# Scale reduction and low-half split of the value matrices in a gated cross-attention and FFN kernel

A Trainium2 kernel in raw Bass, reviewed for correctness before it was run.

## The reference

~~~python
import numpy as np
import jax
import jax.numpy as jnp
def _softmax(x, axis=-1):
    return jax.nn.softmax(x, axis=axis)
def _gelu(x):
    return jax.nn.gelu(x, approximate=True)
def _silu(x):
    return jax.nn.silu(x)
def _sigmoid(x):
    return jax.nn.sigmoid(x)
def _layernorm(x, axis=-1, eps=1e-05):
    m = jnp.mean(x, axis=axis, keepdims=True)
    v = jnp.var(x, axis=axis, keepdims=True)
    return (x - m) / jnp.sqrt(v + eps)
def _scatter_add(tgt, idx, src, axis=0):
    return tgt.at[idx].add(src)
def _segment_sum(src, seg, n):
    return jax.ops.segment_sum(src, seg, n)
kernel_name = 'mk_flamingo_gated_d1_seqx_r4_45ca6b'
def setup_inputs(seed: int=0):
    np.random.seed(seed)
    _w = jnp.asarray
    def _rec_inputs():
        import jax
        import jax.numpy as jnp
        _rk = jax.random.key(seed)
        x = -0.0002928 + 1 * jax.random.normal(jax.random.fold_in(_rk, 1), (4, 512, 512), jnp.float32)
        _lenS = 512 - jax.random.randint(jax.random.fold_in(_rk, 7), (4,), 0, max(1, 512 // 4) + 1, jnp.int32)
        _lenS2 = 64 - jax.random.randint(jax.random.fold_in(_rk, 8), (4,), 0, max(1, 64 // 4) + 1, jnp.int32)
        _ctx_512P = jax.random.normal(jax.random.fold_in(_rk, 11), (4, 16, 128), jnp.float32)
        _ctx_512c = jax.random.dirichlet(jax.random.fold_in(_rk, 511), 0.3 * jnp.ones((16,), jnp.float32), (4, 64))
        _ctx_512t = jnp.einsum('bsk,bkd->bsd', _ctx_512c, _ctx_512P)
        _ctx_512t = _ctx_512t * jax.lax.rsqrt(jnp.mean(jnp.square(_ctx_512t)) + 1e-12) * 0.953939
        ctx_512 = 0.000227908 + 0.99994 * (_ctx_512t + 0.3 * jax.random.normal(jax.random.fold_in(_rk, 611), (4, 64, 128), jnp.float32))
        _g = jax.random.normal(jax.random.fold_in(_rk, 9001), (2, 1), jnp.float32)
        _g = jnp.sign(_g) * jnp.maximum(jnp.abs(_g), 1.0) + (_g == 0) * 1.0
        g_xattn = _g[0]
        g_ffn = _g[1]
        return (x, ctx_512, g_xattn, g_ffn)
    x, ctx_512, g_xattn, g_ffn = _rec_inputs()
    def _L0_xattn_setup():
        import jax, jax.numpy as jnp
        import numpy as np
        B, S, L = (2, 256, 256)
        DIM_Q, H, K, D_C, D_CQ, R = (512, 16, 128, 128, 384, 64)
        def _rope_tables(seq_len, dim, dtype):
            inv_freq = 1.0 / 10000.0 ** (jnp.arange(0, dim, 2, dtype=dtype) / dim)
            t = jnp.arange(seq_len, dtype=dtype)
            freqs = t[:, None] * inv_freq[None, :]
            sin = jnp.repeat(jnp.sin(freqs), 2, axis=-1)
            cos = jnp.repeat(jnp.cos(freqs), 2, axis=-1)
            return (sin, cos)
        def _rotate_half(x):
            h = x.shape[-1] // 2
            return jnp.concatenate([-x[..., h:], x[..., :h]], axis=-1)
        key = jax.random.key(seed)
        ks = jax.random.split(key, 8)
        s_in = 1.0 / np.sqrt(DIM_Q)
        s_k = 1.0 / np.sqrt(K)
        s_cq = 1.0 / np.sqrt(D_CQ)
        s_c = 1.0 / np.sqrt(D_C)
        return {'hidden_q': jax.random.normal(ks[0], (B, S, DIM_Q), jnp.float32), 'kv_c': jax.random.normal(ks[1], (B, L, D_C), jnp.float32), 'Wq': jax.random.normal(ks[2], (H * K, DIM_Q), jnp.float32) * s_in, 'w_kc_q': jax.random.normal(ks[3], (H, K, D_CQ), jnp.float32) * s_k, 'w_kc_kv': jax.random.normal(ks[4], (H, K, D_C), jnp.float32) * s_k, 'W_qr': jax.random.normal(ks[5], (H, D_CQ, R), jnp.float32) * s_cq / np.sqrt(R), 'W_kr': jax.random.normal(ks[6], (H, D_C, R), jnp.float32) * s_c, 'Wo': jax.random.normal(ks[7], (DIM_Q, H * K), jnp.float32) * s_k}
    _L0_xattn_all = _L0_xattn_setup()
    _L0_xattn_in = {k: v for k, v in _L0_xattn_all.items() if k in ('Wq', 'w_kc_q', 'w_kc_kv', 'W_qr', 'W_kr', 'Wo')}
    del _L0_xattn_all
    def _L0_ffn_setup():
        import jax, jax.numpy as jnp
        import numpy as np
        DIM = 512
        HID = 1408
        ZERO_POINT = 128.0
        def _qlinear(x, wq, scale):
            W = (wq.astype(jnp.float32) - ZERO_POINT) * scale[:, None]
            return jnp.einsum('bsd,hd->bsh', x, W)
        key = jax.random.key(seed)
        ks = jax.random.split(key, 7)
        B, S = (4, 512)
        sg = jax.random.uniform(ks[1], (HID,)) * (0.02 / np.sqrt(DIM)) + 0.0001
        su = jax.random.uniform(ks[3], (HID,)) * (0.02 / np.sqrt(DIM)) + 0.0001
        sd = jax.random.uniform(ks[5], (DIM,)) * (0.02 / np.sqrt(HID)) + 0.0001
        return {'x': jax.random.normal(ks[0], (B, S, DIM), dtype=jnp.float32), 'wq_gate': jax.random.randint(ks[2], (HID, DIM), 0, 64, dtype=jnp.int32), 's_gate': sg, 'wq_up': jax.random.randint(ks[4], (HID, DIM), 0, 64, dtype=jnp.int32), 's_up': su, 'wq_down': jax.random.randint(ks[6], (DIM, HID), 0, 64, dtype=jnp.int32), 's_down': sd}
    _L0_ffn_all = _L0_ffn_setup()
    _L0_ffn_in = {k: v for k, v in _L0_ffn_all.items() if k in ('wq_gate', 's_gate', 'wq_up', 's_up', 'wq_down', 's_down')}
    del _L0_ffn_all
    return {'x': x, 'ctx_512': ctx_512, 'g_xattn': g_xattn, 'g_ffn': g_ffn, 'L0_xattn_Wq': _L0_xattn_in['Wq'], 'L0_xattn_w_kc_q': _L0_xattn_in['w_kc_q'], 'L0_xattn_w_kc_kv': _L0_xattn_in['w_kc_kv'], 'L0_xattn_W_qr': _L0_xattn_in['W_qr'], 'L0_xattn_W_kr': _L0_xattn_in['W_kr'], 'L0_xattn_Wo': _L0_xattn_in['Wo'], 'L0_ffn_wq_gate': _L0_ffn_in['wq_gate'], 'L0_ffn_s_gate': _L0_ffn_in['s_gate'], 'L0_ffn_wq_up': _L0_ffn_in['wq_up'], 'L0_ffn_s_up': _L0_ffn_in['s_up'], 'L0_ffn_wq_down': _L0_ffn_in['wq_down'], 'L0_ffn_s_down': _L0_ffn_in['s_down']}
def reference(x, ctx_512, g_xattn, g_ffn, L0_xattn_Wq, L0_xattn_w_kc_q, L0_xattn_w_kc_kv, L0_xattn_W_qr, L0_xattn_W_kr, L0_xattn_Wo, L0_ffn_wq_gate, L0_ffn_s_gate, L0_ffn_wq_up, L0_ffn_s_up, L0_ffn_wq_down, L0_ffn_s_down):
    import jax
    import jax.numpy as jnp
    def _L0_xattn_ref(hidden_q, kv_c, Wq, w_kc_q, w_kc_kv, W_qr, W_kr, Wo):
        import jax, jax.numpy as jnp
        import numpy as np
        B, S, L = (2, 256, 256)
        DIM_Q, H, K, D_C, D_CQ, R = (512, 16, 128, 128, 384, 64)
        def _rope_tables(seq_len, dim, dtype):
            inv_freq = 1.0 / 10000.0 ** (jnp.arange(0, dim, 2, dtype=dtype) / dim)
            t = jnp.arange(seq_len, dtype=dtype)
            freqs = t[:, None] * inv_freq[None, :]
            sin = jnp.repeat(jnp.sin(freqs), 2, axis=-1)
            cos = jnp.repeat(jnp.cos(freqs), 2, axis=-1)
            return (sin, cos)
        def _rotate_half(x):
            h = x.shape[-1] // 2
            return jnp.concatenate([-x[..., h:], x[..., :h]], axis=-1)
        b, s, _ = hidden_q.shape
        l = kv_c.shape[1]
        q_hk = (hidden_q @ Wq.T).reshape(b, s, H, K)
        q_big = jnp.einsum('bshk,hkq->bshq', q_hk, w_kc_q)
        sin, cos = _rope_tables(l, D_C, kv_c.dtype)
        kv_rope = kv_c * cos[None] + _rotate_half(kv_c) * sin[None]
        q_r = jnp.einsum('bshq,hqr->bhsr', q_big, W_qr)
        k_r = jnp.einsum('bld,hdr->bhlr', kv_rope, W_kr)
        scores = jnp.einsum('bhsr,bhlr->bhsl', q_r, k_r)
        attn = jax.nn.softmax(scores, axis=-1)
        ctx_c = jnp.einsum('bhsl,bld->bhsd', attn, kv_rope)
        ctx_lat = jnp.einsum('bhsd,hkd->bshk', ctx_c, w_kc_kv)
        out = ctx_lat.reshape(b, s, H * K) @ Wo.T
        return out
    def _L0_ffn_ref(x, wq_gate, s_gate, wq_up, s_up, wq_down, s_down):
        import jax, jax.numpy as jnp
        import numpy as np
        DIM = 512
        HID = 1408
        ZERO_POINT = 128.0
        def _qlinear(x, wq, scale):
            W = (wq.astype(jnp.float32) - ZERO_POINT) * scale[:, None]
            return jnp.einsum('bsd,hd->bsh', x, W)
        gate = _qlinear(x, wq_gate, s_gate)
        gate = jax.nn.silu(gate)
        up = _qlinear(x, wq_up, s_up)
        return _qlinear(gate * up, wq_down, s_down)
    x = x + jnp.tanh(g_xattn[0]) * _L0_xattn_ref(_layernorm(x, axis=-1), ctx_512, L0_xattn_Wq, L0_xattn_w_kc_q, L0_xattn_w_kc_kv, L0_xattn_W_qr, L0_xattn_W_kr, L0_xattn_Wo)
    x = x + jnp.tanh(g_ffn[0]) * _L0_ffn_ref(_layernorm(x, axis=-1), L0_ffn_wq_gate, L0_ffn_s_gate, L0_ffn_wq_up, L0_ffn_s_up, L0_ffn_wq_down, L0_ffn_s_down)
    return x
_drawn_inputs = setup_inputs
def setup_inputs(seed=0):
    import zlib
    import numpy as np
    out = dict(_drawn_inputs(seed))
    spreads = {}
    factors = {'L0_ffn_s_gate': 4.84, 'L0_ffn_s_up': 5.788, 'L0_ffn_s_down': 4.833}
    for name, (base, spread) in spreads.items():
        noise = np.random.default_rng([zlib.crc32(name.encode()), seed]).standard_normal(out[name].shape)
        drawn = base * np.exp(spread * noise) if base else spread * noise
        out[name] = jnp.asarray(drawn.astype(out[name].dtype))
    for name, factor in factors.items():
        out[name] = (out[name] * factor).astype(out[name].dtype)
    return out
~~~

## The kernel before

This version failed with a data race:

~~~text
RaceCondition: Single-core race (core 0)
WRITE(v_region) without proper synchronization with prior op READ(v_region) which is PE instruction #87, but this WRITE is only synchronized with PE instructions through #84.
Prior Instruction I-1963 :  PE Matmult out=[dt.float32@psum_set+1536:[[4096, 64], [1, 512]]] in=[dt.float32@v_region_set+15360:[[16384, 128], [1, 512]], dt.float32@work_set+7872:[[8192, 128], [1, 64]]] start_tensor_calc=True stop_tensor_calc=True tile_size=(128, 64) tile_position=(0, 0) 
Current Instruction I-937 : DVE TensorScalarPtr wait:S[v_hi_ready]>=15 out=[dt.float16@v_region_set+30720:[[32768, 128], [1, 1024]]] in=[dt.float32@psum_set:[[4096, 128], [1, 1024]], dt.float32@sc_set+2:[[32, 128], [1, 1]], dt.float16@v_region_set+28672:[[32768, 128], [1, 1024]]] op0=AluOpType.mult reverse0=False op1=AluOpType.subtract reverse1=False apply_transpose=False is_tensor_scalar_addr=False is_scalar_tensor_tensor=True is_tensor_tensor_scan=False negate_second_output=False  update:S[v_lo_ready]++1
~~~

Parts that the change does not touch are left out, as marked.

~~~python
import concourse.bass as bass
from concourse import mybir
from contextlib import ExitStack
FP32 = mybir.dt.float32
FP16 = mybir.dt.float16
INT32 = mybir.dt.int32
ALU = mybir.AluOpType
ACT = mybir.ActivationFunctionType
AX = mybir.AxisListType
RMAX = bass.bass_isa.ReduceOp.max
P = 128
B, S, D = 4, 512, 512
H, L = 16, 64
DK = 128
DC = 128
CQ = 384
R = 64
HID = 1408
DCH = D // P
QCH = CQ // P
JCH = HID // P
TPB = S // P
NT = B * TPB
PAIRS = H // 2
BL = B * L
HL = H * L
EPS = 1e-5
ZERO_POINT = 128.0
X_SCALE = 256.0
P_SCALE = 4096.0
TOP = 32768.0
EXACT = 2048.0
TINY = 1e-30
DOWN_J = (3, 3, 3, 2)
PIECES = 3 * 4
HOLE = 3 * 1024
# ... lines 37 to 42 left out
def gated_block(nc, x_d, ctx_d, ctx_swapped_d, cos_d, sin_d, gx_d, gf_d, wq_d, wkcq_d, wkckv_d,
                wqr_d, wkr_d, wo_d, wg_d, wu_d, wd_d, sg_d, su_d, sd_d, out_d):
    ctx = ExitStack()
    with ctx:
        def sb(name, shape, dt):
            return ctx.enter_context(nc.sbuf_tensor(name, shape, dt))
        def sem(name):
            return ctx.enter_context(nc.semaphore(name))
        g_region = sb("g_region", [P, 2 * DCH * B * HL], FP16)
        v_region = sb("v_region", [P, PAIRS * 2 * B * D], FP16)
        x_res = sb("x_res", [P, NT, D], FP32)
        work = sb("work", [P, 8192], FP32)
# ... lines 55 to 72 left out
        row_inv = sb("row_inv", [P, 2, H], FP32)
        part_max = sb("part_max", [P, 20], FP32)
        tens_max = sb("tens_max", [P, 8], FP32)
        all_max = sb("all_max", [P, 8], FP32)
        ffn_max = sb("ffn_max", [P, PIECES], FP32)
# ... lines 78 to 80 left out
        g_all = g_region[:, :].rearrange("p (s c b n) -> p s c b n", s=2, c=DCH, b=B)
        v_all = v_region[:, :].rearrange("p (q s b n) -> p q s b n", q=PAIRS, s=2, b=B)
        g32 = g_region[:, :].bitcast(FP32)
        at = 0
# ... lines 85 to 103 left out
        u_t = work[:, 4096:8192]
        a1t = work[:, 4096:4096 + PAIRS * DK].rearrange("p (q k) -> p q k", q=PAIRS)
        pt = work[:, 4096:6144].bitcast(FP16).rearrange("p (i s q t) -> p i s q t", i=2, s=2, q=PAIRS)
        xn = [work[:, 6144 + i * D:6144 + (i + 1) * D] for i in range(2)]
        xt = work[:, 7168:8192].bitcast(FP16).rearrange("p (i s c t) -> p i s c t", i=2, s=2, c=DCH)
# ... lines 109 to 111 left out
        junk = g_region[:, 2 * at_end:2 * at_end + 4 * D]
        krt = spare[:, :].rearrange("p (q n) -> p q n", q=PAIRS)
        xn2 = [spare[:, i * D:(i + 1) * D] for i in range(TPB)]
        def hole(k):
# ... lines 116 to 132 left out
        psum = ctx.enter_context(nc.psum_tensor("psum", [P, 4096], FP32))
# ... lines 134 to 183 left out
        g_lo_ready = sem("g_lo_ready")
        v_filled = sem("v_filled")
        v_hi_ready = sem("v_hi_ready")
        v_lo_ready = sem("v_lo_ready")
# ... lines 188 to 237 left out
        SLOT_U = PAIRS // 4
        SLOT_V = SLOT_U + H // 4
        SLOT_A1 = SLOT_V + 2 * PAIRS
        SLOT_T2 = SLOT_A1 + 1
        SLOT_G = SLOT_T2 + H // 4
# ... lines 243 to 280 left out
            sp.wait_ge(big_ready, 1)
            again = sp.value_load(big[0:1, 0:1], min_val=0, max_val=1)
            with sp.If(again != 0):
                sp.wait_ge(piece_cast, PIECES)
                sp.wait_ge(piece_maxed, PIECES)
                for n in range(PIECES):
                    if n >= 2:
                        sp.wait_ge(piece_split, n - 1)
                    sp.dma_start(staged_again(n), ffn_src[n]).then_inc(piece_loaded[n % 2], 16)
            with sp.Fori(0, B) as b:
                for i in range(TPB):
                    sp.wait_ge(out_ready, b * TPB + i + 1)
                    sp.dma_start(out_d[:, bass.ds(b * TPB + i, 1), :], o_sb[i].rearrange("p (a n) -> p a n", a=1)) \
                        .then_inc(out_stored[i], 16)
            for i in range(TPB):
                sp.wait_ge(out_stored[i], 16 * (B + 1))
        @block.gpsimd
        def _(pool):
            nc.gpsimd.memset(ident[:, :], 0.0).then_inc(ident_zeroed, 1)
            pool.wait_ge(ident_zeroed, 1)
            nc.gpsimd.affine_select(out=ident[:, :], in_=ident[:, :], compare_op=ALU.not_equal, fill=1.0,
                                    base=0, pattern=[[-1, P]], channel_multiplier=1).then_inc(ident_ready, 1)
            for k in range(2):
                pool.wait_ge(tensor_max, 2 * k + 2)
                nc.gpsimd.partition_all_reduce(all_max[:, 2 * k:2 * k + 2], tens_max[:, 2 * k:2 * k + 2],
                                               P, RMAX).then_inc(max_shared, 1)
            def probabilities(i, m):
                pool.wait_ge(row_inv_ready, i + 1)
                nc.gpsimd.tensor_tensor(by_head(ex[m]), by_head(ex[m]),
                                        row_inv[:, m, :].unsqueeze(2).to_broadcast([P, H, L]), ALU.mult) \
                    .then_inc(probs_ready, 1)
            with pool.Fori(0, B - 1) as g:
                for k in range(TPB):
                    probabilities(g * TPB + k, k % 2)
            for k in range(TPB):
                for n in range(3 * k, 3 * k + 3):
                    pool.wait_ge(piece_loaded[n % 3], 16 * (n // 3 + 1))
                    nc.gpsimd.tensor_scalar(w_hi(n), staged(n), -ZERO_POINT, 1.0, ALU.add, ALU.mult) \
                        .then_inc(piece_cast, 1)
                    if n % 3 == 0:
                        probabilities((B - 1) * TPB + k, k % 2)
            pool.wait_ge(tensor_max, 6)
            nc.gpsimd.partition_all_reduce(all_max[:, 4:8], tens_max[:, 4:8], P, RMAX).then_inc(max_shared, 1)
            pool.wait_ge(big_ready, 1)
            again = pool.value_load(big[0:1, 0:1], min_val=0, max_val=1)
            with pool.If(again != 0):
                pool.wait_ge(attn_ready, NT)
                pool.wait_ge(piece_cast, PIECES)
                for n in range(PIECES):
                    w, k = piece_width(n), n // 4
                    pool.wait_ge(piece_loaded[n % 2], 16 * (PIECES // 3 + n // 2 + 1))
                    if n:
                        pool.wait_ge(piece_split, n)
                    nc.gpsimd.tensor_scalar(w_tmp[:, 0:w], staged_again(n), -ZERO_POINT, w_scale[:, k:k + 1],
                                            ALU.add, ALU.mult).then_inc(tmp_ready, 1)
                    pool.wait_ge(tmp_ready, n + 1)
                    nc.gpsimd.tensor_copy(w_hi(n), w_tmp[:, 0:w]).then_inc(piece_scaled, 1)
                    pool.wait_ge(piece_scaled, n + 1)
                    nc.gpsimd.tensor_tensor(w_lo(n), w_tmp[:, 0:w], w_hi(n), ALU.subtract).then_inc(piece_split, 1)
            with pool.Fori(0, B) as b:
                for i in range(TPB):
                    pool.wait_ge(down_scaled, b * TPB + i + 1)
                    nc.gpsimd.tensor_tensor(o_sb[i], o_sb[i], x_tile(b * TPB + i), ALU.add).then_inc(out_ready, 1)
        @block.scalar
        def _(act):
            squared = [0]
            def squares_of(w, loaded, g):
                act.wait_ge(loaded[g], 16)
                if squared[0] > 0:
                    act.wait_ge(squares_ready, squared[0])
                nc.scalar.activation(junk[:, :], w[:, 4 * g:4 * g + 4, :].rearrange("p h n -> p (h n)"), ACT.Square,
                                     accum_out=part_sum[:, squared[0]:squared[0] + 1]).then_inc(squares_ready, 1)
                squared[0] += 1
            for k in range(2):
                act.wait_ge(kr_filled, k + 1)
                nc.scalar.activation(krt[:, 4 * k:4 * k + 4, :].rearrange("p q n -> p (q n)"), slot(k),
                                     ACT.Copy).then_inc(kr_copied, 1)
            for k in range(4):
                if k < 3:
                    squares_of(wo, wo_loaded, k)
                act.wait_ge(u_filled, k + 1)
                nc.scalar.activation(u_t[:, k * 1024:(k + 1) * 1024], slot(SLOT_U + k), ACT.Copy) \
                    .then_inc(u_copied, 1)
            squares_of(wo, wo_loaded, 3)
            act.wait_ge(v_scales_ready, 1)
            for v in range(2 * PAIRS):
                act.wait_ge(v_filled, v + 1)
                nc.scalar.activation(v_part(0, v), slot(SLOT_V + v), ACT.Copy, scale=s1("v_up")) \
                    .then_inc(v_hi_ready, 1)
                if v >= 12:
                    squares_of(wq, wq_loaded, v - 12)
            act.wait_ge(params_loaded, 80)
            nc.scalar.activation(s1("tanh_x"), gx[:, :], ACT.Tanh).then_inc(tanh_ready, 1)
            nc.scalar.activation(s1("tanh_f"), gf[:, :], ACT.Tanh).then_inc(tanh_ready, 1)
            for k in range(4):
                act.wait_ge(t2_filled, k + 1)
                nc.scalar.activation(t2[:, k * 1024:(k + 1) * 1024], slot(SLOT_T2 + k), ACT.Copy) \
                    .then_inc(t2_copied, 1)
            def normalise(dst, t):
                return nc.scalar.activation(dst, x_tile(t), ACT.Identity, scale=ln_scale[:, bass.ds(t, 1)],
                                            bias=ln_bias[:, bass.ds(t, 1)])
            act.wait_ge(g_scales_ready, 1)
            for h in range(H):
                act.wait_ge(g_filled, h + 1)
                nc.scalar.activation(g_all[:, 0, :, :, h * L:(h + 1) * L].rearrange("p c b l -> p (c b) l"),
                                     slot(SLOT_G + h).rearrange("p (m l) -> p m l", l=L),
                                     ACT.Copy, scale=s1("g_up")).then_inc(g_hi_ready, 1)
                if h >= H - 2:
                    act.wait_ge(ln_ready, 1)
                    normalise(xn[h % 2], h % 2).then_inc(xn_ready, 1)
            act.wait_ge(xt_filled, 1)
            nc.scalar.activation(xt[:, 0, 0].rearrange("p c t -> p (c t)"), xt_ps, ACT.Copy) \
                .then_inc(xt_hi_ready, 1)
            def attention_period(i, k, scores, probs):
                if scores:
                    act.wait_ge(xt_filled, i + 2)
                    nc.scalar.activation(xt[:, (k + 1) % 2, 0].rearrange("p c t -> p (c t)"), xt_ps, ACT.Copy) \
                        .then_inc(xt_hi_ready, 1)
                if probs:
                    act.wait_ge(pt_filled, i)
                    nc.scalar.activation(pt[:, (k + 1) % 2, 0].rearrange("p q t -> p (q t)"), pt_ps, ACT.Copy,
                                         scale=P_SCALE).then_inc(pt_hi_ready, 1)
                if scores:
                    act.wait_ge(shifted_ready, i + 1)
                    nc.scalar.activation(ex[k % 2], ex[k % 2], ACT.Exp, scale=s1("exp_scale")) \
                        .then_inc(exp_ready, 1)
                    normalise(xn[k % 2], (i + 2) % NT).then_inc(xn_ready, 1)
            for k in range(TPB):
                if k == 2:
                    act.wait_ge(ln_ready, 2)
                attention_period(k, k, True, k >= 1)
            act.wait_ge(ln_ready, B)
            with act.Fori(1, B - 1) as g:
                for k in range(TPB):
                    attention_period(g * TPB + k, k, True, True)
            act.wait_ge(ln_ready, B + 1)
            for k in range(TPB):
                attention_period((B - 1) * TPB + k, k, True, True)
                normalise(xn2[k], k).then_inc(xn2_ready, 1)
            def first_parts_of_x2t(b, ps):
                for i in range(TPB):
                    act.wait_ge(x2t_filled, b * TPB + i + 1)
                    nc.scalar.activation(x2t[:, 0, :, i * P:(i + 1) * P],
                                         ps(i).rearrange("p (c t) -> p c t", c=DCH), ACT.Copy) \
                        .then_inc(x2t_hi_ready, 1)
            act.wait_ge(piece_cast, PIECES - 2)
            act.wait_ge(piece_maxed, PIECES - 2)
            first_parts_of_x2t(0, bank)
            attention_period(NT, 0, False, True)
            act.wait_ge(ffn_scales_ready, 1)
            act.wait_ge(ln_ready, 2 * B)
            with act.Fori(0, B) as b:
                for j in range(JCH):
                    act.wait_ge(gate_filled, b * JCH + j + 1)
                    nc.scalar.activation(sil[j % 2], gate_ps(j), ACT.Silu, scale=sg[:, j:j + 1]) \
                        .then_inc(silu_ready, 1)
                    act.wait_ge(hidden_ready, b * JCH + j + 1)
                    nc.scalar.activation(h_all[:, 0, j, :], hid[j % 2], ACT.Copy).then_inc(h_hi_ready, 1)
                    if j in (1, 3, 5, 7):
                        i = j // 2
                        normalise(xn2[i], (b * TPB + TPB + i) % NT).then_inc(xn2_ready, 1)
                first_parts_of_x2t(b + 1, x2t_ps)
        @block.vector
        def _(dve):
            dve.wait_ge(ctx_loaded, 64)
            def by_batch(a):
                return a.rearrange("p (b l) -> p b l", b=B)
            nc.vector.tensor_tensor(by_batch(kvt[:, :]), by_batch(ctx_t),
                                    cos_t.unsqueeze(1).to_broadcast([P, B, L]), ALU.mult).then_inc(rope_step, 1)
            nc.vector.tensor_tensor(by_batch(ctx_s), by_batch(ctx_s),
                                    sin_t.unsqueeze(1).to_broadcast([P, B, L]), ALU.mult).then_inc(rope_step, 1)
            dve.wait_ge(rope_step, 2)
            nc.vector.tensor_tensor(kvt[:, :], kvt[:, :], ctx_s, ALU.add).then_inc(kv_ready, 1)
            maxed = [0]
            def max_of(src):
                nc.vector.tensor_reduce(part_max[:, maxed[0]:maxed[0] + 1], src, AX.X, ALU.max,
                                        apply_absolute_value=True).then_inc(piece_max, 1)
                maxed[0] += 1
            def max_of_four(k):
                dve.wait_ge(piece_max, maxed[0])
                nc.vector.tensor_reduce(tens_max[:, k:k + 1], part_max[:, 4 * k:4 * k + 4], AX.X, ALU.max) \
                    .then_inc(tensor_max, 1)
            steps = [0]
            def step(instruction):
                instruction.then_inc(sc_step, 1)
                steps[0] += 1
                dve.wait_ge(sc_step, steps[0])
            def sum_of_four(k, g):
                dve.wait_ge(squares_ready, 4 * g + 4)
                nc.vector.tensor_reduce(tens_max[:, k:k + 1], part_sum[:, 4 * g:4 * g + 4], AX.X, ALU.add) \
                    .then_inc(tensor_max, 1)
            def fold_scales(first, up):
                largest, squares = all_max[:, first:first + 1], all_max[:, first + 1:first + 2]
                t0, t1 = s1("t0"), s1("t1")
                step(nc.vector.tensor_scalar(t0, largest, largest, float(DK) ** 2, ALU.mult, ALU.mult))
                step(nc.vector.tensor_scalar(t0, t0, squares, TINY, ALU.mult, ALU.max))
                step(nc.vector.tensor_scalar(t1.bitcast(INT32), t0.bitcast(INT32), 1, None, ALU.logical_shift_right))
                step(nc.vector.tensor_scalar(t1.bitcast(INT32), t1.bitcast(INT32), -1.0, float(0x5F3759DF),
                                             ALU.mult, ALU.add))
                step(nc.vector.tensor_scalar(s1(up), t1, 0.9 * TOP, None, ALU.mult))
                step(nc.vector.reciprocal(t1, s1(up)))
            for k in range(4):
                dve.wait_ge(u_copied, k + 1)
                max_of(u_t[:, k * 1024:(k + 1) * 1024])
            max_of_four(0)
            sum_of_four(1, 0)
            dve.wait_ge(max_shared, 1)
            fold_scales(0, "v_up")
            nc.vector.tensor_scalar(s1("v_down"), s1("t1"), 1.0 / P_SCALE, None, ALU.mult) \
                .then_inc(v_scales_ready, 1)
            for v in range(2 * PAIRS):
                dve.wait_ge(v_hi_ready, v + 1)
                nc.vector.scalar_tensor_tensor(out=v_part(1, v), in0=slot(SLOT_V + v), scalar=s1("v_up"),
                                               in1=v_part(0, v), op0=ALU.mult, op1=ALU.subtract) \
                    .then_inc(v_lo_ready, 1)
            for k in range(2):
                dve.wait_ge(a1_filled, k + 1)
                nc.vector.tensor_copy(a1t[:, 4 * k:4 * k + 4].rearrange("p q k -> p (q k)"),
                                      slot(SLOT_A1)[:, k * 512:(k + 1) * 512]).then_inc(a1_copied, 1)
            for k in range(4):
                dve.wait_ge(t2_copied, k + 1)
                max_of(t2[:, k * 1024:(k + 1) * 1024])
            max_of_four(2)
            sum_of_four(3, 1)
            dve.wait_ge(max_shared, 2)
            fold_scales(2, "g_up")
            nc.vector.tensor_scalar(s1("exp_scale"), s1("t1"), 1.0 / X_SCALE, None, ALU.mult) \
                .then_inc(g_scales_ready, 1)
            dve.wait_ge(tanh_ready, 2)
            step(nc.vector.tensor_tensor(s1("attn_gain"), s1("tanh_x"), s1("v_down"), ALU.mult))
            NEWTONS = 3
            LN_STEPS = 3 + 4 * NEWTONS + 1
            def normalisation(call, first, meanvar):
                v, y, c = (newton[:, m, :] for m in range(3))
                scale, bias = ln_scale[:, bass.ds(first, TPB)], ln_bias[:, bass.ds(first, TPB)]
                mean = meanvar[:, :, 0:1].rearrange("p t a -> p (t a)")
                var = meanvar[:, :, 1:2].rearrange("p t a -> p (t a)")
                done = [0]
                def after(instruction):
                    instruction.then_inc(ln_step, 1)
                    done[0] += 1
                    dve.wait_ge(ln_step, call * LN_STEPS + done[0])
                after(nc.vector.tensor_scalar(v, var, EPS, None, ALU.add))
                after(nc.vector.tensor_scalar(y.bitcast(INT32), v.bitcast(INT32), 1, None, ALU.logical_shift_right))
                after(nc.vector.tensor_scalar(y.bitcast(INT32), y.bitcast(INT32), -1.0, float(0x5F3759DF),
                                              ALU.mult, ALU.add))
                for _ in range(NEWTONS):
                    after(nc.vector.tensor_tensor(c, y, y, ALU.mult))
                    after(nc.vector.tensor_tensor(c, c, v, ALU.mult))
                    after(nc.vector.tensor_scalar(c, c, -0.5, 1.5, ALU.mult, ALU.add))
                    after(nc.vector.tensor_tensor(y, y, c, ALU.mult))
                after(nc.vector.tensor_scalar(scale, y, X_SCALE, None, ALU.mult))
                nc.vector.scalar_tensor_tensor(out=bias, in0=mean, scalar=-1.0, in1=scale,
                                               op0=ALU.mult, op1=ALU.mult).then_inc(ln_ready, 1)
            def x_statistics(t):
                dve.wait_ge(x_loaded[t // TPB], 16)
                nc.vector.bn_stats(x_stats[:, t % TPB, :], x_tile(t)).then_inc(stats_ready, 1)
                dve.wait_ge(stats_ready, t + 1)
                nc.vector.bn_aggr(x_meanvar[:, t % TPB, :], x_stats[:, t % TPB, :]).then_inc(meanvar_ready, 1)
                if t % TPB == TPB - 1:
                    dve.wait_ge(meanvar_ready, t + 1)
                    normalisation(t // TPB, t - TPB + 1, x_meanvar)
            for h in range(H):
                dve.wait_ge(g_hi_ready, h + 1)
                nc.vector.scalar_tensor_tensor(
                    out=g_all[:, 1, :, :, h * L:(h + 1) * L].rearrange("p c b l -> p (c b) l"),
                    in0=slot(SLOT_G + h).rearrange("p (m l) -> p m l", l=L), scalar=s1("g_up"),
                    in1=g_all[:, 0, :, :, h * L:(h + 1) * L].rearrange("p c b l -> p (c b) l"),
                    op0=ALU.mult, op1=ALU.subtract).then_inc(g_lo_ready, 1)
                if 8 <= h < 8 + TPB:
                    x_statistics(h - 8)
            def hold():
                dve.wait_ge(tanh_ready, 2)
            def attention_period(i, k, scores, probs, attn):
                m = k % 2
                if scores:
                    dve.wait_ge(scores_ready, i + 1)
                    nc.vector.tensor_reduce(row_max[:, m, :], by_head(scores_ps(k)), AX.X, ALU.max) \
                        .then_inc(row_max_ready, 1)
                    dve.wait_ge(row_max_ready, i + 1)
                    nc.vector.tensor_tensor(by_head(ex[m]), by_head(scores_ps(k)),
                                            row_max[:, m, :].unsqueeze(2).to_broadcast([P, H, L]),
                                            ALU.subtract).then_inc(shifted_ready, 1)
                    dve.wait_ge(xt_hi_ready, i + 2)
                    nc.vector.tensor_tensor(xt[:, (k + 1) % 2, 1].rearrange("p c t -> p (c t)"), xt_ps,
                                            xt[:, (k + 1) % 2, 0].rearrange("p c t -> p (c t)"),
                                            ALU.subtract).then_inc(xt_lo_ready, 1)
                if probs:
                    dve.wait_ge(pt_hi_ready, i)
                    nc.vector.scalar_tensor_tensor(out=pt[:, (k + 1) % 2, 1].rearrange("p q t -> p (q t)"),
                                                   in0=pt_ps, scalar=P_SCALE,
                                                   in1=pt[:, (k + 1) % 2, 0].rearrange("p q t -> p (q t)"),
                                                   op0=ALU.mult, op1=ALU.subtract).then_inc(pt_lo_ready, 1)
                if scores:
                    dve.wait_ge(exp_ready, i + 1)
                    nc.vector.tensor_reduce(row_sum[:, m, :], by_head(ex[m]), AX.X, ALU.add) \
                        .then_inc(row_sum_ready, 1)
                    dve.wait_ge(row_sum_ready, i + 1)
                    nc.vector.reciprocal(row_inv[:, m, :], row_sum[:, m, :]).then_inc(row_inv_ready, 1)
                if attn:
                    dve.wait_ge(attn_ready, i - 1)
                    nc.vector.scalar_tensor_tensor(out=x_tile(i - 2), in0=out_ps, scalar=s1("attn_gain"),
                                                   in1=x_tile(i - 2), op0=ALU.mult, op1=ALU.add) \
                        .then_inc(x1_ready, 1)
                    hold()
                    dve.wait_ge(x1_ready, i - 1)
                    nc.vector.bn_stats(stats[:, (k + 2) % TPB, :], x_tile(i - 2)).then_inc(x1_stats_ready, 1)
                    hold()
                    dve.wait_ge(x1_stats_ready, i - 1)
                    nc.vector.bn_aggr(meanvar[:, (k + 2) % TPB, :], stats[:, (k + 2) % TPB, :]) \
                        .then_inc(x1_meanvar_ready, 1)
            def batch_normalisation(g):
                dve.wait_ge(x1_meanvar_ready, g * TPB)
                normalisation(B - 1 + g, (g - 1) * TPB, meanvar)
            def maxima_of_pieces(n0, n1):
                for n in range(n0, n1):
                    dve.wait_ge(piece_loaded[n % 3], 16 * (n // 3 + 1))
                    nc.vector.tensor_reduce(ffn_max[:, n:n + 1], staged(n), AX.X, ALU.max,
                                            apply_absolute_value=True).then_inc(piece_maxed, 1)
            dve.wait_ge(xt_hi_ready, 1)
            nc.vector.tensor_tensor(xt[:, 0, 1].rearrange("p c t -> p (c t)"), xt_ps,
                                    xt[:, 0, 0].rearrange("p c t -> p (c t)"), ALU.subtract) \
                .then_inc(xt_lo_ready, 1)
            for k in range(TPB):
                attention_period(k, k, True, k >= 1, k >= 2)
                for t in range(TPB + 3 * k, TPB + 3 * k + 3):
                    x_statistics(t)
            with dve.Fori(1, B - 1) as g:
                for k in range(TPB):
                    attention_period(g * TPB + k, k, True, True, True)
                    if k == 1:
                        batch_normalisation(g)
            for k in range(TPB):
                i = (B - 1) * TPB + k
                attention_period(i, k, True, True, True)
                if k == 1:
                    batch_normalisation(B - 1)
                maxima_of_pieces(3 * k, 3 * k + 3)
            def second_parts_of_x2t(b, ps):
                for i in range(TPB):
                    dve.wait_ge(x2t_hi_ready, b * TPB + i + 1)
                    nc.vector.tensor_tensor(x2t[:, 1, :, i * P:(i + 1) * P],
                                            ps(i).rearrange("p (c t) -> p c t", c=DCH),
                                            x2t[:, 0, :, i * P:(i + 1) * P], ALU.subtract) \
                        .then_inc(x2t_lo_ready, 1)
            second_parts_of_x2t(0, bank)
            attention_period(NT, 0, False, True, True)
            step(nc.vector.tensor_tensor(sgsu[:, :], sg[:, :], su[:, :], ALU.mult))
            nc.vector.tensor_reduce(tens_max[:, 7:8], sgsu[:, :], AX.X, ALU.max,
                                    apply_absolute_value=True).then_inc(tensor_max, 1)
            dve.wait_ge(piece_maxed, PIECES)
            nc.vector.tensor_reduce(tens_max[:, 4:7], ffn_max[:, :].rearrange("p (m n) -> p m n", m=3),
                                    AX.X, ALU.max).then_inc(tensor_max, 1)
            dve.wait_ge(max_shared, 3)
            step(nc.vector.tensor_scalar(w_big, all_max[:, 4:7], EXACT - ZERO_POINT, None, ALU.is_gt))
            step(nc.vector.tensor_reduce(s1("t0"), w_big, AX.X, ALU.max))
            nc.vector.tensor_copy(big[:, :], s1("t0")).then_inc(big_ready, 1)
            step(nc.vector.tensor_scalar(w_bound, all_max[:, 4:7], ZERO_POINT, None, ALU.add))
            step(nc.vector.reciprocal(w_scale, w_bound))
            step(nc.vector.tensor_scalar(w_scale, w_scale, EXACT, 1.0, ALU.mult, ALU.subtract))
            step(nc.vector.tensor_tensor(w_scale, w_scale, w_big, ALU.mult))
            step(nc.vector.tensor_scalar(w_scale, w_scale, 1.0, None, ALU.add))
            step(nc.vector.reciprocal(w_inv, w_scale))
            step(nc.vector.tensor_tensor(s1("t0"), w_bound[:, 0:1], w_bound[:, 1:2], ALU.mult))
            step(nc.vector.tensor_tensor(s1("t0"), s1("t0"), all_max[:, 7:8], ALU.mult))
            step(nc.vector.tensor_scalar(s1("h_bound"), s1("t0"), float(D) * D, TINY, ALU.mult, ALU.max))
            step(nc.vector.reciprocal(s1("t1"), s1("h_bound")))
            step(nc.vector.tensor_scalar(s1("gate_k"), w_inv[:, 0:1], 1.0 / X_SCALE, None, ALU.mult))
            step(nc.vector.tensor_scalar(s1("up_k"), w_inv[:, 1:2], s1("t1"), TOP / X_SCALE, ALU.mult, ALU.mult))
            step(nc.vector.tensor_scalar(s1("down_k"), w_inv[:, 2:3], s1("h_bound"), 1.0 / TOP, ALU.mult, ALU.mult))
            step(nc.vector.tensor_tensor(s1("down_k"), s1("down_k"), s1("tanh_f"), ALU.mult))
            step(nc.vector.tensor_scalar(sg[:, :], sg[:, :], s1("gate_k"), None, ALU.mult))
            step(nc.vector.tensor_scalar(su[:, :], su[:, :], s1("up_k"), None, ALU.mult))
            nc.vector.tensor_scalar(down_row[:, :], down_row[:, :], s1("down_k"), None, ALU.mult) \
                .then_inc(ffn_scales_ready, 1)
            attention_period(NT + 1, 1, False, False, True)
            batch_normalisation(B)
            for i in range(TPB):
                dve.sem_inc(out_stored[i], 16)
            dve.wait_ge(ffn_scales_ready, 1)
            with dve.Fori(0, B) as b:
                for j in range(JCH):
                    dve.wait_ge(up_filled, b * JCH + j + 1)
                    dve.wait_ge(silu_ready, b * JCH + j + 1)
                    nc.vector.scalar_tensor_tensor(out=hid[j % 2], in0=up_ps(j), scalar=su[:, j:j + 1],
                                                   in1=sil[j % 2], op0=ALU.mult, op1=ALU.mult) \
                        .then_inc(hidden_ready, 1)
                    dve.wait_ge(h_hi_ready, b * JCH + j + 1)
                    nc.vector.tensor_tensor(h_all[:, 1, j, :], hid[j % 2], h_all[:, 0, j, :], ALU.subtract) \
                        .then_inc(h_lo_ready, 1)
                second_parts_of_x2t(b + 1, x2t_ps)
                for i in range(TPB):
                    dve.wait_ge(down_filled, b * TPB + i + 1)
# ... lines 674 to 676 left out
        def _(pe):
            pe.wait_ge(wkr_loaded, 16)
            pe.wait_ge(kv_ready, 1)
            for q in range(PAIRS):
                last = nc.tensor.matmul(psum[:, q * BL:(q + 1) * BL], wkr[:, q * P:(q + 1) * P], kvt[:, :],
                                        start=True, stop=True)
# ... lines 683 to 692 left out
            pe.wait_ge(u_copied, 4)
            for v in range(2 * PAIRS):
                q = v // 2
                if v % 4 == 0:
# ... lines 697 to 699 left out
                for m in range(2):
                    b = v % 2 * 2 + m
                    for h in (2 * q, 2 * q + 1):
                        half = (h % 2) * L
                        at_u = h * BL + b * L
                        last = nc.tensor.matmul(slot(SLOT_V + v)[half:half + L, m * D:(m + 1) * D],
                                                u_t[:, at_u:at_u + L], wo[:, h, :], start=True, stop=True)
                last.then_inc(v_filled, 1)
            pe.wait_ge(v_lo_ready, 2 * PAIRS - 3)
            for q in range(PAIRS):
                if q % 2 == 0:
                    pe.wait_ge(keys_loaded[q // 2], 32)
# ... lines 712 to 719 left out
            for h in range(H):
                if h % 8 == 0:
                    pe.wait_ge(a1_copied, h // 8 + 1)
                if h % 4 == 0 and h < 12:
                    pe.wait_ge(v_lo_ready, 2 * PAIRS - 2 + h // 4)
                elif h == 12:
                    pe.wait_ge(a1_copied, 2)
# ... lines 727 to 732 left out
            for h in range(H):
                if h % 4 == 0:
                    pe.wait_ge(wq_loaded[h // 4], 16)
                if h < 4:
                    pe.wait_ge(t2_copied, max(h + 1, t2_at(h) // 4 + 1))
                else:
                    pe.wait_ge(g_lo_ready, h - 3)
# ... lines 740 to 751 left out
            def attention_period(i, k, b, scores, probs, attn):
# ... lines 753 to 766 left out
                if probs:
                    pe.wait_ge(probs_ready, i)
                    if not isinstance(i, int) or i >= 2:
                        pe.wait_ge(pt_lo_ready, i - 1)
                    for q in range(PAIRS):
                        last = nc.tensor.transpose(pt_ps[:, q * P:(q + 1) * P],
                                                   ex[(k + 1) % 2][:, q * P:(q + 1) * P], ident[:, :])
                    last.then_inc(pt_filled, 1)
                if attn:
# ... lines 776 to 778 left out
                    bb = b if k % TPB >= 2 else b - 1
                    for q in range(PAIRS):
                        for sx, sy in ((0, 0), (0, 1), (1, 0)):
                            last = nc.tensor.matmul(out_ps, pt[:, k % 2, sx, q, :], v_at(q, sy, bb),
                                                    start=q == 0 and sx + sy == 0,
                                                    stop=q == PAIRS - 1 and sx == 1)
                    last.then_inc(attn_ready, 1)
            pe.wait_ge(ident_ready, 1)
# ... lines 787 to 844 left out
def kernel(x, ctx_512, g_xattn, g_ffn, L0_xattn_Wq, L0_xattn_w_kc_q, L0_xattn_w_kc_kv, L0_xattn_W_qr,
# ... lines 846 to 883 left out
    for name, v in laid:
        v = np.ascontiguousarray(v)
        arrays[f"in_{name}"] = v
        aps.append(nc.dram_tensor(f"in_{name}", v.shape, mybir.dt.from_np(v.dtype), kind="ExternalInput").ap())
    aps.append(nc.dram_tensor("out_0", (P, NT, D), FP32, kind="ExternalOutput").ap())
# ... lines 889 to 893 left out
~~~

## The change

The kernel folds `Wo` into per-head value matrices and stores each scaled product as an fp16 high part, written by ScalarE, plus an fp16 remainder, written by VectorE. The output reuses the SBUF region that still holds `wo`, so the change makes the next-to-last remainder wait until the last group of value matmuls has read `wo`. The four partial maxima of each folded tensor are now taken from the four most recently written columns of `part_max`. The second reduction, over `t2`, therefore sees exactly the maxima of `t2`.

~~~diff
--- before.py
+++ after.py
@@ -457,9 +457,9 @@
                                         apply_absolute_value=True).then_inc(piece_max, 1)
                 maxed[0] += 1
             def max_of_four(k):
                 dve.wait_ge(piece_max, maxed[0])
-                nc.vector.tensor_reduce(tens_max[:, k:k + 1], part_max[:, 4 * k:4 * k + 4], AX.X, ALU.max) \
+                nc.vector.tensor_reduce(tens_max[:, k:k + 1], part_max[:, maxed[0] - 4:maxed[0]], AX.X, ALU.max) \
                     .then_inc(tensor_max, 1)
             steps = [0]
             def step(instruction):
                 instruction.then_inc(sc_step, 1)
@@ -489,8 +489,10 @@
             nc.vector.tensor_scalar(s1("v_down"), s1("t1"), 1.0 / P_SCALE, None, ALU.mult) \
                 .then_inc(v_scales_ready, 1)
             for v in range(2 * PAIRS):
                 dve.wait_ge(v_hi_ready, v + 1)
+                if v == 2 * PAIRS - 2:
+                    dve.wait_ge(v_filled, v + 2)
                 nc.vector.scalar_tensor_tensor(out=v_part(1, v), in0=slot(SLOT_V + v), scalar=s1("v_up"),
                                                in1=v_part(0, v), op0=ALU.mult, op1=ALU.subtract) \
                     .then_inc(v_lo_ready, 1)
             for k in range(2):
~~~

## The check

The check is the build for the chip, then a run in the instruction-level simulator with its race detector on. The run must end, and the outputs must be finite and agree with the reference within bounds. The ways it can end:

A. it passes
B. a data race: two accesses to the same memory (SBUF, PSUM or DRAM) that nothing orders, a PSUM bank conflict among them
C. a semaphore race: a wait that different increments can meet, or an increment or clear that is not ordered with a wait and can change what the wait sees
D. deadlock or hang: instructions wait on each other for ever, whether the build finds the cycle, the simulator stops, or the run times out
E. NaN or inf turns up in an output or on the way
F. wrong values: finite, but they differ from the reference by more than the check allows
G. a read of memory that was never written or still holds another tile's data, or an access out of bounds
H. the build refuses the kernel: no space, an operand or instruction that the hardware rules do not allow, or a check of the builder such as low-precision accumulation
I. the chip stops the program with an error

## The review, before the run

**Overlap of `v_region` and `wo`.** The race report places the matmul's moving operand at fp32 offset 15360 and `u_t` at work+7872. That gives h=14, b=3, hence v=15, m=1. So `wo` fills fp32 8192..16383 of `v_region`, 512 per head.

Pair q writes 2048 fp32 from q*2048. For q >= 4 its high parts cover heads 4q-16 and 4q-15, and its low parts cover 4q-14 and 4q-13.
- q=4 to 6: the highest head overwritten is 11, at q=6. PE last reads it at v=11, so it is dead.
- q=7 high parts cover heads 12 and 13, last read at v=13. ScalarE waits for `v_filled` 15 and 16. Safe.
- q=7, v=14 low covers head 14, which PE still reads at v=15. The new `dve.wait_ge(v_filled, v + 2)` asks for 16, the increment on the last matmul of v=15. Closed.
- q=7, v=15 low covers head 15. `v_hi_ready` 16 already implies `v_filled` 16.

ScalarE also reads `wo` in `squares_of`. VectorE passed `squares_ready` 4 in `sum_of_four(1, 0)` before any low write.

**Deadlock from the new wait.** PE must finish v=15 without needing the low part of v=14. The earlier trace shows PE instruction #87, a v=15 matmul, done before that write. No wait stands between it and the group's last matmul. The next PE wait is `v_lo_ready` 13, which v=12 satisfies. `v_filled` reaches exactly 16 and only PE increments it.

**PSUM slots.** Four slots of 1024 columns.
- A1 is slot 22%4=2, freed by v=12, matching the wait for 13.
- T2 uses slots 3, 0, 1, 2, guarded by `v_lo_ready` 14, 15, 16 and `a1_copied` 2. These match v=13, 14, 15 and A1.
- G starts at slot 3. The `t2_copied` waits cover h<4, and `g_lo_ready` h-3 covers the rest.

**Maxima.** `maxed[0]` is 4, then 8, so the slices are 0:4 and 4:8. The old second slice, 8:12, was never written. `dve.wait_ge(piece_max, maxed[0])` orders the writes. `tensor_max` reaches 2, 4 and 6, matching the three Pool waits.

**Scales.** The bound squared is largest² · 128² · sum of squares, a valid Cauchy bound over 128 partitions. The rsqrt guess errs by about 3.5%, and the 0.9 factor covers it. The bound is loose by roughly a thousandfold. Scaled V and G are then only single digits, but fp16 high plus low still leaves an absolute error near 1e-7. `v_down` and `exp_scale` undo the right factors.

VectorE rewrites `t1` in the second fold. Its earlier reader, the `v_down` instruction, is ordered through `v_scales_ready`, ScalarE and `v_hi_ready`.

**`junk` in `g_region`.** Only `squares_of` writes it, and each later write waits on `squares_ready`. ScalarE's `g_all` writes wait for `g_scales_ready`, which follows `squares_ready` 8.

**`wq` squares.** ScalarE had passed the waits for `wq_loaded[0]` and `[1]` before v=14 in the earlier run, so these loads do not depend on the end of the V phase.

**LayerNorm and attention counts.** `LN_STEPS` is 16, as issued. Calls run 0..7 in order, and `ln_ready` reaches 8. The reuse of `x_meanvar` is ordered by a later VectorE instruction's own wait. The interleaved casts, maxima and probabilities in the last batch advance without a cycle: cast 3k needs only the maxima taken after the preceding period.

**FFN loop.** Reuse of `hid` is ordered through `hidden_ready` and `h_hi_ready`. Each `out_stored` gets 16 from VectorE plus four stores, giving 80 = 16*(B+1). The weights lie in 0..63, so the `again` branch is not taken.

**Least trusted place.** The hand-over from T2 through G to attention. The earlier run stopped before it, and some of its PE waits and the buffer placement of `wq`, `t2` and the x loads are not shown. A second overlay race could lie there. If the x loads reuse `wq`'s buffer behind PE progress, `t2_copied` already orders ScalarE's square reads.

Chances: A 68%, B 12%, C 2%, D 4%, E 3%, F 6%, G 2%, H 2%, I 1%.

Forecast: A

## The result

The version passed the check.

## Why

**The race that stopped the earlier version.** The race report fixes the layout. The matmul reads `v_region` at fp32 offset 15360 and `work` at 7872. Since `u_t` begins at 4096, 7872 - 4096 = 3776 = 14*256 + 3*64, so h=14 and b=3. That is v=15, m=1.

Head 14 at offset 15360 with 512 fp32 per head puts `wo` at 8192..16383. The write lands at fp16 offset 30720, which is 7*4096 + 2048. It is `v_part(1, 14)`, and it covers fp32 15360..15871, exactly head 14.

Before the change, this write's own wait was for `v_hi_ready` 15. ScalarE gives that after `v_filled` 15, so nothing covered the matmuls of v=15. Now `dve.wait_ge(v_filled, v + 2)` asks for 16. The sixteenth increment sits on the last matmul of v=15, and the Trainium skill's TensorE page says matmuls complete in program order. The reported read is therefore finished.

**Why one guarded trip is enough for PE's reads of `wo`.** Pair q overwrites heads 4q-16 to 4q-13 (for q >= 4), which pairs 2q-8 and 2q-7 read. When pair q's parts are written, every pair up to q-1 is done. This covers q <= 6, and at q=7 it covers the high parts, heads 12 and 13. Only the low parts at q=7 remain: v=14 has the new wait, and v=15 has `v_hi_ready` 16, which implies `v_filled` 16.

**No hang from the new wait.** In PE's code the whole v loop stands before `pe.wait_ge(v_lo_ready, 2 * PAIRS - 3)`, so the increment to 16 comes before that wait, which needs 13, given by v=12. Lines 697 to 699, inside the v loop, are left out, but in the earlier run PE instruction #87, of v=15, came before the write of v=14's low part, so they do not need it. The later waits for 14, 15 and 16 free slots 3, 0 and 1 for T2, matching v=13, 14 and 15.

**The maxima.** `maxed[0]` is 4 at the first call of `max_of_four` and 8 at the second, so the slices are 0:4 and 4:8. The old second slice, 8:12, has no writer in the printed code, where `max_of` is called eight times. The earlier run stopped on the race, so what that slice would have done was not run. Unwritten memory holds NaN in the simulator.

**Small slips that would break it (not run).**
- Waiting for `v + 1` adds nothing to what `v_hi_ready` already implies, and the race stays.
- Waiting for 17 never ends, because the loop gives sixteen increments.
- Guarding v=15 in place of v=14 leaves the reported write as it was.
- Keeping `4 * k` with k=2 reads columns 8:12.

**What the evidence does not settle.** No run shows either edit alone. Most of the loads, the placement of several buffers and parts of PE's code are left out, so the pass vouches for them rather than a line. The `again` branch needs a weight of magnitude above 1920; the check draws weights in 0..63, so its body was not exercised.

## On a chip

A simulator pass leaves open all real timing; no chip run is shown. The Trainium skill's DMA page warns that two transfers in flight on one semaphore can meet a wait early; the code that issues the first loads on `piece_loaded[n % 3]` is not printed, so the pass vouches for that point rather than a line. The body of the `again` branch also stays open, as the code and the drawn weights show.

## The review in hindsight

The forecast was right. The deciding step was to turn the offsets of the race report into h=14, b=3, v=15, lay `wo` over fp32 8192..16383, and then check every pair. That showed that, among the V-phase writes over `wo`, v=14's low part was the only one not ordered after PE's reads, and that 16 was the right count. Reading PE instruction #87 as proof that PE gets into v=15 without that write was a sound use of the earlier run, and it closed the hang.

One step was right as far as it went but incomplete. The review says that ScalarE "had passed the waits for `wq_loaded[0]` and `[1]`" and concludes "so these loads do not depend on the end of the V phase". The report does imply the first two loads, since `v_hi_ready` 15 comes after `squares_of` for v=12 and v=13. It says nothing of `wq_loaded[2]`, which ScalarE needs before v=15's high part, nor of `wq_loaded[3]`. The code that issues those loads is left out, so they should have been kept as an open point; the pass closes them.

The place named as least trusted, from T2 through G to attention, held.

## What to carry to other kernels

When an output is written over an input that is still being read, list for each write which input rows it covers and which trip last reads them. Then compare that trip with the count the writer has actually waited for; here one write, the low part of v=14, fell short, by one increment. Check that the added wait names a count the other engine reaches without needing the delayed write. When a helper that appends to columns is called again, derive the slice it reads from its own counter and count the columns written.
